# A change to a kernel

A Trainium2 kernel in raw Bass. Each change is traced through the code before it is run; then its result is given, and at the end why.

## The inputs

The reference program's inputs, by name, type and shape:

~~~text
x: float32 [16, 256, 128]
ctx_768: float32 [16, 64, 96]
L0_attn_Wqkv: float32 [384, 128]
L0_attn_Wout: float32 [128, 128]
L0_attn_bout: float32 [128]
L0_xattn_Wq: float32 [128, 128]
L0_xattn_Wk: float32 [96, 128]
L0_xattn_Wv: float32 [96, 128]
L0_xattn_Wo: float32 [128, 128]
L0_xattn_bo: float32 [128]
L0_ffn_gate_w: float32 [64, 128]
L0_ffn_gate_b: float32 [64]
L0_ffn_w1: float32 [64, 88, 128]
L0_ffn_w2: float32 [64, 128, 88]
L0_ffn_w3: float32 [64, 88, 128]
L0_ffn_ws1: float32 [176, 128]
L0_ffn_ws2: float32 [128, 176]
L0_ffn_ws3: float32 [176, 128]
L1_attn_W_qkv: float32 [128, 3072]
L1_attn_b_qkv: float32 [3072]
L1_attn_W_out: float32 [1024, 128]
L1_attn_b_out: float32 [128]
L1_xattn_Wq: float32 [128, 1024]
L1_xattn_Wk: float32 [96, 1024]
L1_xattn_Wv: float32 [96, 1024]
L1_xattn_Wo: float32 [1024, 128]
L1_xattn_bo: float32 [128]
L1_ffn_router_prob: float32 [4, 256, 4]
L1_ffn_norm_w: float32 [128]
L1_ffn_norm_b: float32 [128]
L1_ffn_q_w: float32 [128, 128]
L1_ffn_q_b: float32 [128]
L1_ffn_k_w: float32 [128, 128]
L1_ffn_k_b: float32 [128]
L1_ffn_v_w: float32 [128, 128]
L1_ffn_v_b: float32 [128]
L1_ffn_o_w: float32 [128, 128]
L1_ffn_o_b: float32 [128]
~~~

## The kernel

This version passes the check below. Parts that the changes do not touch are left out, as marked.

~~~python
import numpy as np
import concourse.bass as bass
from concourse import mybir
from contextlib import ExitStack
FP32 = mybir.dt.float32
BF16 = mybir.dt.bfloat16
I32 = mybir.dt.int32
U32 = mybir.dt.uint32
ALU = mybir.AluOpType
ACT = mybir.ActivationFunctionType
AX = mybir.AxisListType
SEQS, T, D = 16, 256, 128
TOK = SEQS * T
CTX, DC = 64, 96
E, TOPK, CAP = 64, 6, 64
FI = 88
EPS = 1e-5
ROUNDS = CAP // 8
XW = D + E
BIG = 3.0e38
AB = (0, 1)
ITERS = SEQS // 2
class Attn:
    def __init__(self, name, heads, dh, ctx=False, causal=None, scale=None):
        self.name, self.heads, self.dh, self.ctx, self.causal = name, heads, dh, ctx, causal
        self.scale = scale
        self.big = dh == 64
        self.per = 32 // dh if not self.big else 0
        self.keys = CTX if ctx else T
# ... lines 30 to 34 left out
NESTED = [(e, D >> e) for e in range(4)]
S_STEPS = {L0: [(jp, kind) for jp in range(2) for kind in ("low", "high0", "high1")],
           L0X: [0], L1: list(range(8)), L1X: [0, 1],
           L1F: [(jp, qtile) for jp in range(2) for qtile in range(2)]}
ROUNDS_T = {L0: 4, L0X: 1, L1: 4, L1X: 2, L1F: 2}
def woven(*rows):
    spread = [((n + 0.5) / len(row), r, step) for r, row in enumerate(rows) for n, step in enumerate(row)]
    return [step for _, _, step in sorted(spread, key=lambda x: x[:2])]
def context_steps(a, s):
    return [("K", a, s, 0), ("CK", a, s, 0), ("V", a, s, 0)]
def project_steps(a, s):
    st = lambda kind, *n: [(kind, a, s, i) for i in n]
    scores = len(S_STEPS[a])
    if a is L1:
        out = st("Q", 0, 1) + st("C", 0) + st("S", 0, 1, 2, 3)
    elif a is L1X:
        out = st("S", 0, 1)
    elif a is L0X:
        out = st("Q", 0) + st("C", 0) + st("S", 0)
    else:
        out = st("Q", 0) + st("C", 0) + st("S", 0) + st("V", 0) + st("S", *range(1, scores))
    return out + st("N", 0)
def head_steps(a, s):
    out = []
    for g in range(ROUNDS_T[a]):
        out += [("T", a, s, g, k) for k in range(2 if a is L1 else 1)]
        if g:
            out.append(("P", a, s, g - 1))
    return out + [("P", a, s, ROUNDS_T[a] - 1)]
def tail_steps(a, s, meanwhile=()):
    if a.big:
        out = [("D", a, s, 0), *meanwhile, ("B", a, s, 0), ("B", a, s, 1), ("W", a, s, 0), ("W", a, s, 1)]
    else:
        out = [("A1", a, s, 0), *meanwhile, ("A2", a, s, 0), ("W", a, s, 0)]
    return out + [("L", a, s, 0)]
def fold_steps():
    return [("KA", "X", 0, i) for i in range(4)] + [("VW", "X", s, i) for s in AB for i in range(2)]
def phase1_streams():
    main = lambda s: project_steps(L0, s) + head_steps(L0, s) + tail_steps(L0, s)
    cross = lambda s: (context_steps(L0X, s) + [("XT", L0X, s, 0)] + project_steps(L0X, s) + head_steps(L0X, s)
                       + tail_steps(L0X, s))
    router = lambda s: ([("XT", "R", s, 0)] + [(k, "R", s, 0) for k in ("R1", "RN", "R2", "R3")]
                        + ([("RL", "R", s, i) for i in range(4)] if s == 1 else []))
    return [main(s) for s in AB] + [cross(s) for s in AB] + [router(s) for s in AB] + [fold_steps()]
def early_steps(s):
    st = lambda kind, *n: [(kind, L1, s, i) for i in n]
    return [("XT", L1, s, 0)] + st("K", 0, 1, 2, 3) + st("Q", 2, 3) + st("C", 1) + st("S", 4, 5, 6, 7)
def phase3_streams():
    front = lambda s: [("Z", "F", s, 0), ("Y", "F", s, 0), ("L", "F", s, 0)] + early_steps(s)
    values = lambda s: [("V", L1, s, i) for i in range(4)]
    main = lambda s: (project_steps(L1, s) + head_steps(L1, s)
                      + tail_steps(L1, s, [("CK", L1X, s, 0)])
                      + [("XT", L1X, s, 0)] + project_steps(L1X, s) + head_steps(L1X, s) + tail_steps(L1X, s)
                      + [("XT", L1F, s, 0)] + project_steps(L1F, s) + head_steps(L1F, s) + tail_steps(L1F, s))
    return [main(s) for s in AB] + [front(s) for s in AB] + [values(s) for s in AB]
# ... lines 90 to 95 left out
def interleaved(streams, turns, aheads):
    at = [n % len(stream) for n, stream in zip(aheads, streams)]
    out = []
    for turn in turns.split():
        k = "ABCDEFG".index(turn[0])
        for _ in range(int(turn[1:] or 1)):
            out.append((streams[k][at[k]], 1 if at[k] < aheads[k] else 0))
            at[k] = (at[k] + 1) % len(streams[k])
    assert sorted(map(str, out)) == sorted(str((step, 1 if i < n else 0)) for stream, n in zip(streams, aheads)
                                           for i, step in enumerate(stream))
    return out
UNIT_BANK = (0, 2, 4, 5, 6, 7)
UNITS = len(UNIT_BANK)
RINGS = {"p1": {"Q": (0, 1), "O": (2, 3), "M": (4, 5)},
# ... lines 110 to 148 left out
def turned(steps):
    out, now = set(), None
    for step in 2 * [step for step, _ in steps]:
        own = tilings(step)
        if len(own) == 2:
            own = own[::-1] if now == own[1] else own
            (out.add if own != tilings(step) else out.discard)(step)
        now = own[-1] if own else now
    return out
# ... lines 158 to 160 left out
        self.last = [0] * UNITS
        rings = RINGS[tag]
        turn = {k: 0 for k in rings}
        for step, ahead in steps:
# ... lines 165 to 172 left out
    def same_unit(self, fill, other):
        return self.use[fill][0] == self.use[other][0]
def decoder_program(nc, inp, out):
    ctx = ExitStack()
    with ctx:
        def sb(name, shape, dt=FP32):
            return ctx.enter_context(nc.sbuf_tensor(name, shape, dt))
        def sem(name):
            return ctx.enter_context(nc.semaphore(name))
        def pair(name, shape, dt=FP32):
            return [sb(f"{name}{s}", shape, dt) for s in AB]
        flat = lambda t: t.rearrange("p a b -> p (a b)")
        xg = nc.dram_tensor("xg", [TOK, XW], FP32, kind="Internal").ap()
        zd = nc.dram_tensor("zd", [TOK * TOPK, D], FP32, kind="Internal").ap()
        xz = nc.dram_tensor("xz", [TOK, D], FP32, kind="Internal").ap()
        ad = nc.dram_tensor("ad", [SEQS * D, 1024], FP32, kind="Internal").ap()
        vd = nc.dram_tensor("vd", [SEQS * D, 1024], FP32, kind="Internal").ap()
        ident = sb("ident", [128, 128])
# ... lines 191 to 217 left out
        ws13 = w_shared[:, 0:4 * FI].rearrange("p (a b) -> p a b", a=4)
        ws2 = w_shared[0:FI, 4 * FI:4 * FI + 256].rearrange("p (a b) -> p a b", a=2)
# ... lines 220 to 325 left out
        tokens_t = [flat(x3_in[0][:, :, :])] + [w_late[:, E * FI + T * n:E * FI + T * n + T] for n in range(11)]
# ... lines 327 to 341 left out
        def fold_of(h):
            n = 8 * (h // 8) + 4 * (h % 2) + h // 2 % 4
            return fold_k[n // 6][0:DC, 128 * (n % 6):128 * (n % 6) + 128]
        psum = ctx.enter_context(nc.psum_tensor("psum", [128, 8, 512], FP32))
# ... lines 346 to 393 left out
        LAYERS = {"p1": (L0, L0X), "p3": (L1, L1X, L1F)}
        CASTS_K = {L1: 1, L1X: 2, L1F: 3}
        plan = {"p1": interleaved(phase1_streams(), TURNS1, AHEAD1),
                "p3": interleaved(phase3_streams(), TURNS3, AHEAD3)}
        def carry_wait(eng):
            eng.sem_inc(passed, 1)
# ... lines 400 to 404 left out
            def __init__(self, tag, it, later=0):
                self.tag, self.it, self.later, self.y = tag, it, later, sync[tag]
            def at(self, per, n):
                return self.it * per + (self.later * per + n)
            def unit_at(self, step, i, extra):
                b, n = ledger[self.tag].use[step, i]
                per = ledger[self.tag].per[b]
                return self.it * per + ((self.later + 1 - ledger[self.tag].ahead[step]) * per + n + extra)
            def may_fill(self, step, i=0):
                return self.free(step, i), self.unit_at(step, i, 1)
            def filled(self, step, i=0):
                return self.full(step, i), self.unit_at(step, i, 1)
            def drained(self, step, i=0):
                return self.free(step, i), self.unit_at(step, i, 2)
            def follows(self, step, other, i=0, j=0):
                return ledger[self.tag].same_unit((step, i), (other, j))
            def bank(self, step, i=0):
                return psum[:, UNIT_BANK[ledger[self.tag].use[step, i][0]], :]
            def pair(self, step, i=0):
                b = UNIT_BANK[ledger[self.tag].use[step, i][0]]
                return psum[:, b:b + 2, :]
            def full(self, step, i=0):
                return self.y.full[ledger[self.tag].use[step, i][0]]
            def free(self, step, i=0):
                return self.y.free[ledger[self.tag].use[step, i][0]]
            def count(self, steps, step):
                at, ahead = place[self.tag][step]
                body, n = self.it + self.later - ahead, 0
                for other in steps:
                    p, a = place[self.tag][other]
                    n += max(0, min(ITERS, body + a + (1 if p <= at else 0)))
                return n
            def summed(self, which, s):
                last = lambda a: ("W", a, s, 1 if a.big else 0)
                return self.count([last(a) for a in LAYERS[self.tag]], last(which))
            def normed(self, which, s):
                return self.count([("L", a, s, 0) for a in LAYERS[self.tag]], ("L", which, s, 0))
            def attn(self, a, s):
                first = lambda x: ("XT" if x is L1X else "Q", x, s, 0)
                return self.count([first(x) for x in LAYERS[self.tag]], first(a))
            def q_cast(self, a, s):
                cast = lambda x: ("XT" if x is L1X else "C", x, s, 0)
                return self.count([cast(x) for x in LAYERS[self.tag]], cast(a))
            def k_cast(self, a):
                return self.at(1, 1) if self.tag == "p1" else self.at(3, CASTS_K[a])
            def narrow(self, a, s):
                if self.tag == "p3":
                    return self.once()
                steps = {L0: ("C", L0, s, 0), L0X: ("CK", L0X, s, 0)}
                return self.count(list(steps.values()), steps[a])
            def divided(self, a, s):
                return self.once() if self.tag == "p3" else self.count([("A1", x, s, 0) for x in (L0, L0X)], ("A1", a, s, 0))
            def wide(self, a):
                return self.at(2, 1 if a is L1 else 2)
            def before(self):
                return View(self.tag, self.it - 1, self.later)
            def tokens(self, s):
                return tokens_t[2 * (self.it + self.later) + s]
            def once(self):
                return self.at(1, 1)
            def first(self):
                return self.it + self.later == 0
        def previous_x(a):
            return {L0X: L0, "R": L0X, L1X: L1, L1F: L1X}[a]
        def x_source(tag, a, s):
            if a is L1:
                return x_ffn[s]
            if a == "R":
                return xs[s][:, :, 0:D]
            if a is L1F:
                return x_norm[s][:, :, :]
            return x_tok[s][:, :, :]
        def tri_queries(a):
            return 128 if a is L0 else 0
        rows64 = lambda n: slice(64 * n, 64 * n + 64)
        rows32 = lambda n: slice(32 * n, 32 * n + 32)
        def tensor_step(pe, v, step):
# ... lines 482 to 495 left out
            elif kind == "Q":
# ... lines 497 to 500 left out
                elif i == 0 and not v.follows(step, ("XT", a, s, 0)):
                    pe.wait_ge(*v.drained(("XT", a, s, 0)))
                pe.wait_ge(*v.may_fill(step))
                w = {L0: w0_qkv, L0X: wx_q, L1: w1_qkv, L1F: wf_qkv}[a]
# ... lines 505 to 512 left out
            elif kind == "K":
# ... lines 514 to 519 left out
                else:
                    if i == 0:
                        pe.wait_ge(*v.drained(("XT", a, s, 0)))
                    for j in range(2):
                        c = 8 + 2 * i + j
# ... lines 525 to 527 left out
            elif kind == "V":
                i, bank = step[3], v.bank(step)
                pe.wait_ge(*v.may_fill(step))
                if a is L1:
                    if i == 0:
                        pe.wait_ge(*v.drained(("XT", a, s, 0)))
                    t, half = i // 2, i % 2
                    last = mm(bank[:, :], xt[s][:, t * 128:(t + 1) * 128],
# ... lines 536 to 876 left out
            elif kind == "R1":
                if not v.follows(step, ("XT", "R", s, 0)):
                    pe.wait_ge(*v.drained(("XT", "R", s, 0)))
                pe.wait_ge(*v.may_fill(step))
                bank = v.bank(step)
# ... lines 882 to 901 left out
            def __init__(self, pe, v):
                self.pe, self.v, self.first, self.count = pe, v, {}, [0] * UNITS
            def leave_out(self, step):
                for i in range(len(fills(step))):
                    unit = ledger[self.v.tag].use[step, i][0]
                    if not self.count[unit]:
                        self.first[unit] = step, i
                    self.count[unit] += 1
            def pass_on(self, unit):
                if self.count[unit]:
                    self.pe.wait_ge(*self.v.may_fill(*self.first[unit]))
                    self.pe.sem_inc(self.v.y.full[unit], self.count[unit])
                    self.pe.sem_inc(self.v.y.free[unit], self.count[unit])
                    self.count[unit] = 0
            def before(self, step):
                for i in range(len(fills(step))):
                    self.pass_on(ledger[self.v.tag].use[step, i][0])
        def scalar_step(act, v, step):
# ... lines 920 to 1000 left out
            elif kind == "T":
# ... lines 1002 to 1008 left out
                for i in range(len(fills(step))):
                    act.wait_ge(*v.filled(step, i))
                    nc.scalar.activation(prob_of[a][s][:, slot + 2 * i:slot + 2 * i + 2, 0:n], v.pair(step, i)[:, :, 0:n], ACT.Exp,
                                         scale=a.scale).then_inc(v.free(step, i), 1)
            elif kind == "P":
                g = step[3]
# ... lines 1015 to 1045 left out
        def layer_norm_sums(dve, v, s, which, src):
            y = v.y
            for t in range(2):
                last = nc.vector.bn_stats(stats_of[which][s][:, t, :], src[:, t, :])
            last.then_inc(y.stats_ready[s], 1)
            dve.wait_ge(y.stats_ready[s], v.summed(which, s))
            carry_wait(dve)
            for t in range(2):
                last = nc.vector.bn_aggr(moments_of[which][s][:, t, :], stats_of[which][s][:, t, :])
            last.then_inc(y.moments_ready[s], 1)
# ... lines 1056 to 1069 left out
        def vector_step(dve, v, step):
            kind, a, s = step[0], step[1], step[2]
            y, tt = v.y, nc.vector.tensor_tensor
            if kind == "C":
# ... lines 1074 to 1078 left out
                elif a is L0 or a is L1F:
# ... lines 1080 to 1082 left out
                    tt(km[a][s], qt[s][:, 1, :].unsqueeze(1).to_broadcast([128, n, T]),
                       mine.unsqueeze(2).to_broadcast([128, n, T]), ALU.mult).then_inc(y.k_masked[s], 1)
            elif kind == "CK":
                if a is L1X:
                    dve.wait_ge(y.fold_in[s], v.at(32, 32))
                    nc.vector.tensor_copy(a_xb[s], a_x[s]).then_inc(y.k16[s], 1)
                else:
# ... lines 1090 to 1093 left out
                    tt(km[a][s], k1.to_broadcast([128, 2, CTX]),
                       slot_mask[:, 4:6].unsqueeze(2).to_broadcast([128, 2, CTX]), ALU.mult).then_inc(y.k_masked[s], 1)
            elif kind == "V" and a in (L1, L1F):
                i, bank = step[3], v.bank(step)
# ... lines 1098 to 1130 left out
            elif kind == "D":
# ... lines 1132 to 1137 left out
                for i in range(2):
# ... lines 1139 to 1141 left out
                    if i == 0:
                        split(r, part, part_cols[:, 0:1], r, ALU.mult, ALU.add).then_inc(y.r_split[s], 1)
                        dve.wait_ge(y.r_split[s], v.at(6, n + 2))
                for t in range(2):
# ... lines 1146 to 1148 left out
            elif kind == "B":
# ... lines 1150 to 1154 left out
                else:
                    unit = flat(prob[s][:, 2 * i:2 * i + 2, :])
                tt(unit, unit, flat(v.pair(step)), ALU.mult).then_inc(v.free(step), 1)
            elif kind == "A1":
                dve.wait_ge(*v.filled(step))
# ... lines 1160 to 1164 left out
                tt(dst, by_head[:, :, 0:a.dh], rec_of[a][s][:, 0:n].unsqueeze(2).to_broadcast([128, n, a.dh]),
                   ALU.mult).then_inc(v.free(step), 1)
            elif kind == "W" and (step[3] or not a.big):
                step = ("W", a, s, 0)
                dve.wait_ge(*v.filled(step))
                dve.wait_ge(y.res_ready[s], v.attn(a, s))
                tt(summed_of[a][s], v.bank(step)[:, 0:256].rearrange("p (t d) -> p t d", t=2), res_of[a][s],
                   ALU.add).then_inc(v.free(step), 1)
                dve.wait_ge(*v.drained(step))
                layer_norm_sums(dve, v, s, a, summed_of[a][s])
            elif kind == "L":
# ... lines 1176 to 1187 left out
                else:
                    if a is L0 and not v.first():
                        dve.wait_ge(*v.before().drained(("XT", L0X, s, 0)))
                        dve.wait_ge(y.res_ready[s], v.before().attn(L0X, s))
                    layer_norm_apply(dve, v, s, a, summed_of[a][s], x_tok[s])
            elif kind == "R1":
# ... lines 1194 to 1197 left out
                dve.wait_ge(y.r_link[s], v.at(7, 1))
                nc.vector.tensor_scalar(c[:, 0:2], c[:, 4:6], -1.0, None, ALU.mult).then_inc(y.r_neg[s], 1)
            elif kind == "RN":
                link = [1]
                if v.first():
                    dve.wait_ge(weights1_in, 16 * len(loads1))
                def linked(ins):
                    link[0] += 1
                    ins.then_inc(y.r_link[s], 1)
                    dve.wait_ge(y.r_link[s], v.at(7, link[0]))
                    carry_wait(dve)
# ... lines 1209 to 1225 left out
            elif kind == "R3":
# ... lines 1227 to 1231 left out
                dve.wait_ge(zeroed, 24 * 16)
                tt(new, v.bank(step)[rows, 0:256], token_key[rows, :], ALU.add).then_inc(v.free(step), 1)
                dve.wait_ge(*v.drained(step))
                tt(new, new, r_maskt[s][rows, :], ALU.mult).then_inc(y.r_keyed[s], 1)
                nc.vector.tensor_scalar(token_key[rows, :], token_key[rows, :], -16.0 * T, None, ALU.add).then_inc(
                    y.key_moved[s], 1)
            elif kind == "RL":
# ... lines 1239 to 1256 left out
            elif kind == "Z":
# ... lines 1258 to 1260 left out
                nc.vector.tensor_reduce(x_sum[s], routed[s].rearrange("p t k d -> p t d k"), axis=AX.X,
                                        op=ALU.add).then_inc(y.f_link[s], 1)
            elif kind == "Y":
                dve.wait_ge(y.f_link[s], v.at(3, 1))
                dve.wait_ge(y.x_in[s], v.at(16, 16))
                tt(x_ffn[s][:, :, :], x_sum[s], x3_in[s][:, :, :], ALU.add).then_inc(y.f_link[s], 1)
                dve.wait_ge(y.f_link[s], v.at(3, 2))
                for t in range(2):
                    last = nc.vector.bn_stats(stats_f[s][:, t, :], x_ffn[s][:, t, :])
                last.then_inc(y.f_link[s], 1)
                dve.wait_ge(y.f_link[s], v.at(3, 3))
                carry_wait(dve)
                for t in range(2):
                    last = nc.vector.bn_aggr(moments_f[s][:, t, :], stats_f[s][:, t, :])
                last.then_inc(y.f_moments_ready[s], 1)
        def pool_step(pool, v, step):
            kind, a, s = step[0], step[1], step[2]
            y = v.y
            if kind == "Y":
                pool.wait_ge(y.f_moments_ready[s], v.once())
                nc.gpsimd.tensor_tensor(rstd_f[s][:, :], moments_f[s][:, :, 1], eps[:, 0:2], ALU.add).then_inc(
                    y.f_rstd_ready[s], 1)
                pool.wait_ge(y.f_rstd_ready[s], v.at(2, 1))
                nc.gpsimd.tensor_tensor(rstd_f[s][:, :], rstd_f[s][:, :], power[:, 0:2], ALU.pow).then_inc(
                    y.f_rstd_ready[s], 1)
            if kind == "W" and (step[3] or not a.big):
# ... lines 1287 to 1289 left out
                if a is L1X:
                    nc.gpsimd.tensor_tensor(rstd_of[which][s][:, 2:4], moments_of[which][s][:, :, 1], scale_v[:, 0:2], ALU.mult).then_inc(
                        y.scaled[s], 1)
                    pool.wait_ge(y.scaled[s], v.once())
                    nc.gpsimd.tensor_tensor(rstd_of[which][s][:, 2:4], rstd_of[which][s][:, 2:4], eps[:, 2:4], ALU.add)
                nc.gpsimd.tensor_tensor(rstd_of[which][s][:, 0:2], moments_of[which][s][:, :, 1], eps[:, 0:2], ALU.add).then_inc(
                    y.eps_added[s], 1)
                pool.wait_ge(y.eps_added[s], v.summed(which, s))
                nc.gpsimd.tensor_tensor(rstd_of[which][s][:, 0:n], rstd_of[which][s][:, 0:n], power[:, 0:n], ALU.pow).then_inc(
                    y.rstd_ready[s], 1)
            if kind == "Q" and step[3] == 0 or (kind, a) == ("XT", L1X):
# ... lines 1301 to 1310 left out
                if a is L1F:
                    add(res_of[a][s], src, bias, ALU.add).then_inc(y.once_added[s], 1)
                    pool.wait_ge(y.once_added[s], v.once())
                    bias = res_of[a][s]
                add(res_of[a][s], src, bias, ALU.add).then_inc(y.res_ready[s], 1)
        def load1(sp, seq, s):
            row = lambda name: inp[name][bass.ds(seq, 1), :, :]
            sp.dma_start(x_in[s], row("x").rearrange("o (t p) d -> p (o t) d", p=128)).then_inc(p1.x_in[s], 16)
            sp.dma_start(xt_in[s], row("xT").rearrange("o d t -> d (o t)")).then_inc(p1.x_in[s], 16)
        def load_context(sp, y, seq, s):
            sp.dma_start(ctx_t[s][:, :, :], inp["ctxT2"][bass.ds(seq, 1), :, :].rearrange(
                "o d (a k) -> d (o a) k", a=2)).then_inc(y.ctx_in[s], 16)
        def load_fold_context(sp, it):
            sp.dma_start(ctx_f[:, :, :], inp["ctxT2"][bass.ds(2 * it, 2), :, 0:CTX].rearrange("s d k -> d s k")).then_inc(
                p1.fold_ctx_in, 16)
        def load_fold_a(sp, seq, s):
            sp.dma_start(a_x[s], ad[bass.ds(seq * D, D), :]).then_inc(p3.fold_in[s], 16)
        def load_fold_v(sp, seq, s):
            sp.dma_start(flat(vw_x[s]), vd[bass.ds(seq * D, D), :]).then_inc(p3.fold_in[s], 16)
        def load3(sp, seq, s):
            sp.dma_start(x3_in[s][:, :, :], xz[bass.ds(seq * T, T), :].rearrange(
                "(t p) w -> p t w", p=128)).then_inc(p3.x_in[s], 16)
        def load_routed(sp, seq, s):
            sp.dma_start(routed[s].rearrange("p t k d -> p t (k d)"), zd[bass.ds(seq * T * TOPK, T * TOPK), :].rearrange(
                "(t p k) d -> p t (k d)", p=128, k=TOPK)).then_inc(p3.routed_in[s], 16)
        def transfer_step(sp, v, step, more):
# ... lines 1337 to 1364 left out
            elif kind == "Y" and more:
                sp.wait_ge(y.f_link[s], v.at(3, 1))
                load_routed(sp, seq + 2, s)
            elif kind == "Q" and a is L1 and step[3] == 0 and more:
                sp.wait_ge(*v.drained(("XT", L1, s, 0)))
                sp.wait_ge(y.res_ready[s], v.attn(L1, s))
                load3(sp, seq + 2, s)
# ... lines 1372 to 1376 left out
            def body(it, aheads, left=ITERS):
                for step, ahead in plan[tag]:
                    if ahead in aheads:
                        transfer_step(sp, View(tag, it, ahead), step, left > ahead + 1)
# ... lines 1381 to 1388 left out
        NB, CHUNKS = 8, 4
# ... lines 1390 to 1393 left out
        slot_key, slot_hi, slot_lo, x_row, z_row = [
            x_tok[0][:, 0, 32 * n:32 * n + 32].bitcast(I32) if n < 4 else x_tok[0][:, 1, 0:32].bitcast(I32) for n in range(5)]
        rows_of = lambda t, n, w: t[:, 0:n * w].rearrange("p (n w) -> p n w", w=w)
        e_x = [rows_of(t, 16, XW)[:, 8 * c:8 * c + 8, :] for t in (flat(prob[0][:, :, :]), flat(union_ab[:, :, :])) for c in AB]
        e_y = [flat(qt[c // 2][:, 4 * (c % 2):4 * (c % 2) + 4, :]).rearrange("p (n d) -> p n d", d=D) for c in range(CHUNKS)]
        e_w1 = rows_of(w_late, E, FI)
        e_w3_first = rows_of(flat(prob[1][:, :, :]), 32, FI)
        e_w3 = [e_w3_first[:, 0:16, :], e_w3_first[:, 16:32, :]] + [rows_of(flat(t[:, :, :]), 16, FI) for t in v_big]
        e_w2 = [kt[p][0:FI, :, :].rearrange("p a (b d) -> p (a b) d", d=D) for p in AB]
        e_xt = [flat(kb[p][:, :, :]).bitcast(FP32) for p in AB]
        e_h = [flat(qb[p][0:FI, :, :]).bitcast(FP32) for p in AB]
        score = [x_tok[1][:, 0, 16 * c:16 * c + 8] for c in range(CHUNKS)]
        f_act = [flat(t[0:FI, :, :]) for t in vx]
        f_hid = [t[0:FI, 0:512].rearrange("p (i t) -> p i t", i=2) for t in va]
        F_STORES = (range(0, 7), range(7, 12), range(12, 14), range(14, 16))
        BEFORE_EXPERTS = 5
        LAST_STEPS = BEFORE_EXPERTS + CHUNKS + 1
        f_store = [p for p, seqs in enumerate(F_STORES) for _ in seqs]
        XT_BANK, UP_BANKS, Y_BANK, F_BANKS, Z_BANK = 0, (2, 3, 4), 6, (1, 5), 7
        merged = sem("merged")
        sort_link = sem("sort_link")
        slots_full = sem("slots_full")
        w13_in = sem("w13_in")
        w2_in = [sem(f"w2_in{p}") for p in AB]
        gathered = [sem(f"gathered{c}") for c in range(CHUNKS)]
        scattered = sem("scattered")
        e_xt_full = sem("e_xt_full")
        e_xt_ready = sem("e_xt_ready")
        e_h_full = sem("e_h_full")
        e_act = sem("e_act")
        e_link = sem("e_link")
        e_h_ready = sem("e_h_ready")
        e_y_full = sem("e_y_full")
        e_y_ready = sem("e_y_ready")
        scores_ready = sem("scores_ready")
        f_h_full = sem("f_h_full")
        f_tanh = sem("f_tanh")
        f_link = sem("f_link")
        f_h_ready = sem("f_h_ready")
        f_z_full = sem("f_z_full")
        f_z_out = sem("f_z_out")
        f_stored = [sem(f"f_stored{p}") for p in range(4)]
        p3_ready = sem("p3_ready")
        def expert_steps():
            rest = iter(range(1, SEQS))
            def shared(n):
                out = []
                for k in [k for _, k in zip(range(n), rest)]:
                    out += [("F1", k), ("F2", k - 1)]
                return out
            out = [("F1", 0), ("merge", 0)] + shared(1) + [("slots", 0)] + shared(BEFORE_EXPERTS)
            for c in range(CHUNKS):
                beside = shared(1 if c < CHUNKS - 1 else 0)
                out += [("XT", c, 0), ("XT", c, 1)] + beside[:1] + [("UP", c), ("DOWN", c, 0)] + beside[1:] + [("DOWN", c, 1)]
            return out + shared(SEQS) + [("F2", SEQS - 1)]
        def experts_tensor(pe):
            mm = nc.tensor.matmul
            for b in range(UNITS):
                pe.wait_ge(p1.free[b], ITERS * ledger["p1"].per[b] + ledger["p1"].last[b] + 1)
            for step in expert_steps():
                kind, c = step[0], step[1]
                if kind == "merge":
                    pe.wait_ge(p1.sorted, ITERS * 2 * ROUNDS + 1)
                    for u in AB:
                        last = mm(psum[0:E, Y_BANK, CAP * u:CAP * u + CAP], ident[:, E * u:E * u + E], lists,
                                  start=True, stop=True)
                    last.then_inc(merged, 1)
                elif kind == "slots":
                    pe.wait_ge(sort_link, 2 * ROUNDS - 1)
                    for u in AB:
                        last = mm(psum[64 * u:64 * u + 64, Y_BANK, 0:32], final, ident[0:E, u:E:2], start=True, stop=True)
                    last.then_inc(slots_full, 1)
                elif kind == "F1":
                    if c:
                        pe.wait_ge(f_h_ready, c)
                    for i in range(4):
                        last = mm(psum[0:FI, F_BANKS[i // 2], 256 * (i % 2):256 * (i % 2) + 256], ws13[:, i, :], tokens_t[c],
                                  start=True, stop=True)
                        if i == 1:
                            last.then_inc(f_h_full, 1)
                    last.then_inc(f_h_full, 1)
                elif kind == "F2":
                    pe.wait_ge(f_h_ready, c + 1)
                    if c:
                        pe.wait_ge(f_z_out, c)
                    for t in range(2):
                        z, rows = psum[:, Z_BANK, 128 * t:128 * t + 128], slice(128 * t, 128 * t + 128)
                        for i in AB:
                            mm(z, f_hid[c % 2][:, i, rows], ws2[:, i, :], start=(i == 0), stop=False)
                        last = mm(z, tokens_t[c][:, rows], ident[:, :], start=False, stop=True)
                    last.then_inc(f_z_full, 1)
                elif kind == "XT":
                    if step[2] == 0:
                        pe.wait_ge(gathered[c], 16 * NB)
                    if c or step[2]:
                        pe.wait_ge(e_xt_ready, 2 * c + step[2])
                    for n in range(4):
                        last = nc.tensor.transpose(psum[:, XT_BANK, n * 128:n * 128 + 128],
                                                   e_x[c][:, 4 * step[2] + n, 0:D], ident[:, :])
                    last.then_inc(e_xt_full, 1)
                elif kind == "UP":
                    pe.wait_ge(e_xt_ready, 2 * c + 2)
                    if c == 0:
                        pe.wait_ge(w13_in, 16 * (len(raws) + 4))
                    for n in range(NB):
                        pair = 4 * c + n // 2
# ... lines 1500 to 1510 left out
                elif kind == "DOWN":
                    part = 2 * c + step[2]
                    if step[2] == 0:
                        pe.wait_ge(w2_in[c % 2], 16 * (c // 2) + 16)
                    if part:
                        pe.wait_ge(e_y_ready, part)
                    for n in range(4 * step[2], 4 * step[2] + 4):
                        if n % 2 == 0:
                            pe.wait_ge(e_h_ready, 4 * c + n // 2 + 1)
                        for u in AB:
                            o = n * 128 + 64 * u
                            last = mm(psum[64 * u:64 * u + 64, Y_BANK, (n % 4) * 128:(n % 4) * 128 + 128],
                                      e_h[c % 2][:, o:o + 64], e_w2[c % 2][:, 2 * n + u, :], start=True, stop=True)
                    last.then_inc(e_y_full, 1)
        def experts_scalar(act):
            for step in expert_steps():
                kind, c = step[0], step[1]
                if kind == "F1":
                    act.wait_ge(f_h_full, 2 * c + 1)
                    nc.scalar.activation(f_act[c % 2], psum[0:FI, F_BANKS[0], :], ACT.Tanh, scale=0.5).then_inc(f_tanh, 1)
                elif kind == "F2":
                    act.wait_ge(f_z_full, c + 1)
                    nc.scalar.copy(tokens_t[c], psum[:, Z_BANK, 0:256]).then_inc(f_z_out, 1)
                elif kind == "XT":
                    act.wait_ge(e_xt_full, 2 * c + step[2] + 1)
                    nc.scalar.copy(e_xt[c % 2][:, 512 * step[2]:512 * step[2] + 512], psum[:, XT_BANK, :]).then_inc(
                        e_xt_ready, 1)
                elif kind == "UP":
                    for q in range(4):
                        pair = 4 * c + q
                        act.wait_ge(e_h_full, pair + 1)
                        if c >= 2 and q == 0:
                            act.wait_ge(e_y_full, 2 * c - 2)
                        nc.scalar.activation(e_h[c % 2][:, 256 * q:256 * q + 256], psum[0:FI, UP_BANKS[pair % 3], 0:256],
                                             ACT.Tanh, scale=0.5).then_inc(e_act, 1)
        def prepare_tables(part):
            ms, cp, ts, fused = nc.vector.memset, nc.vector.tensor_copy, nc.vector.tensor_scalar, nc.vector.scalar_tensor_tensor
            if part == 0:
                ts(ident_add[:, :], ident[:, :], 320.0, None, ALU.mult)
                for u in AB:
                    cp(ones_x[rows64(u), :, :], ones_g[rows64(u), u, :, :])
            elif part < 3:
                s = part - 1
                for r in (0, 64):
                    for j in range(2):
                        ts(shift[s][r:r + 32, j, 0:128], ident[r:r + 32, r + 31:r + 32].to_broadcast([32, 128]), -250.0, None,
                           ALU.mult)
                ms(shift_big[s], 0.0)
            elif part == 3:
                for u in range(2):
                    cp(masks[:, u, 0:256].rearrange("p (n k) -> p n k", n=2),
                       tri_s[:, 2 * u, :].unsqueeze(1).to_broadcast([128, 2, 128]))
                ms(masks[:, :, 256:384], -250.0)
            elif part < 6:
                r = 64 * (part - 4)
                low, high = slice(r, r + 32), slice(r + 32, r + 64)
                row = ident[low, r + 31:r + 32].unsqueeze(2).to_broadcast([32, 4, 128])
                fused(sel_m[low], row, 320.0, sel_h[low, 0:4, :], ALU.mult, ALU.add)
                cp(sel_m[high], sel_h[high, 0:4, :])
        def experts_vector(dve):
            ts, fused, tt = nc.vector.tensor_scalar, nc.vector.scalar_tensor_tensor, nc.vector.tensor_tensor
            links = [0]
            def linked(ins):
                links[0] += 1
                ins.then_inc(sort_link, 1)
                dve.wait_ge(sort_link, links[0])
            for step in expert_steps():
                kind, c = step[0], step[1]
                if kind == "merge":
                    dve.wait_ge(merged, 1)
                    cur, spare = psum[0:E, Y_BANK, 0:2 * CAP], [both_b, both]
                    for r in range(ROUNDS):
                        top = final[:, 8 * r:8 * r + 8]
                        linked(nc.vector.max(top, cur))
                        if r < ROUNDS - 1:
                            nxt = spare[r % 2]
                            linked(nc.vector.match_replace(nxt, top, cur, 0.0))
                            cur = nxt
                elif kind == "slots":
                    dve.wait_ge(slots_full, 1)
                    linked(nc.vector.tensor_copy(slot_key, psum[:, Y_BANK, 0:32]))
                    ts(slot_hi, slot_key, 3, None, ALU.arith_shift_right)
                    linked(ts(slot_lo, slot_key, 7, None, ALU.bitwise_and))
                    linked(ts(slot_key, slot_hi, -1.0, float(TOK), ALU.mult, ALU.add))
                    ts(x_row, slot_key, float(TOK - 1), None, ALU.min)
                    linked(ts(slot_key, slot_key, float(TOPK), None, ALU.mult))
                    linked(tt(z_row, slot_key, slot_lo, ALU.add))
                elif kind == "F1":
                    h1, h3 = [psum[0:FI, b, :] for b in F_BANKS]
                    hid = flat(f_hid[c % 2])
                    dve.wait_ge(f_tanh, c + 1)
                    if c >= 2:
                        dve.wait_ge(f_z_full, c - 1)
                    fused(hid, f_act[c % 2], 1.0, h1, ALU.add, ALU.mult).then_inc(f_link, 1)
                    dve.wait_ge(f_link, c + 1)
                    dve.wait_ge(f_h_full, 2 * c + 2)
                    fused(hid, hid, 0.5, h3, ALU.mult, ALU.mult).then_inc(f_h_ready, 1)
                    if c >= LAST_STEPS:
                        prepare_tables(c - LAST_STEPS)
                elif kind == "XT" and step[2] == 0:
                    dve.wait_ge(gathered[c], 16 * NB)
                    for u in AB:
                        rows, first = slice(64 * u, 64 * u + 64), D + 16 * c + u
                        of = e_x[c][rows, :, :].rearrange("p n w -> p (n w)")
                        last = nc.vector.tensor_copy(score[c][rows, :], of[:, first:first + 7 * (XW + 2) + 1:XW + 2])
                    last.then_inc(scores_ready, 1)
                elif kind == "UP":
                    for q in range(4):
                        pair = 4 * c + q
                        bank = psum[0:FI, UP_BANKS[pair % 3], :]
                        h = e_h[c % 2][:, 256 * q:256 * q + 256]
                        dve.wait_ge(e_act, pair + 1)
                        fused(h, h, 1.0, bank[:, 0:256], ALU.add, ALU.mult).then_inc(e_link, 1)
                        dve.wait_ge(e_link, pair + 1)
                        fused(h, h, 0.5, bank[:, 256:512], ALU.mult, ALU.mult).then_inc(e_h_ready, 1)
                elif kind == "DOWN":
                    n = slice(4 * step[2], 4 * step[2] + 4)
                    dve.wait_ge(scores_ready, c + 1)
                    dve.wait_ge(e_y_full, 2 * c + step[2] + 1)
                    tt(e_y[c][:, n, :], psum[:, Y_BANK, :].rearrange("p (n d) -> p n d", n=4),
                       score[c][:, n].unsqueeze(2).to_broadcast([128, 4, D]), ALU.mult).then_inc(e_y_ready, 1)
        def experts_pool(pool):
            pool.wait_ge(sort_link, 2 * ROUNDS + 4)
# ... lines 1634 to 1644 left out
            for c in range(CHUNKS):
                for n in range(NB):
# ... lines 1647 to 1649 left out
                    pool.indirect_dma_start(
                        out=zd[:, :], out_offset=bass.IndirectOffsetOnAxis(ap=z_row[:, j:j + 1].bitcast(U32), axis=0),
                        in_=e_y[c][:, n, :], in_offset=None, bounds_check=TOK * TOPK - 1, oob_is_err=False,
                    ).then_inc(scattered, 16)
        def experts_transfers(sp):
            for q in AB:
                sp.wait_ge(p1.r_keyed[q], ITERS)
            sp.dma_start(e_w3_first, inp["w3T"][:, 0:32, :]).then_inc(w13_in, 16)
            for p in AB:
                sp.dma_start(e_w2[p], inp["w2T"][:, 16 * p:16 * p + 16, :]).then_inc(w2_in[p], 16)
            for p in AB:
                sp.dma_start(e_w3[2 + p], inp["w3T"][:, 32 + 16 * p:48 + 16 * p, :]).then_inc(w13_in, 16)
            for dst, name in late3:
                sp.dma_start(dst, dram(name)).then_inc(weights_in, 16)
            for step in expert_steps():
                kind, c = step[0], step[1]
                if kind == "F2":
                    sp.wait_ge(f_z_out, c + 1)
                    sp.dma_start(xz[c * T:c * T + T, :].rearrange("(t p) w -> p t w", p=128),
                                 tokens_t[c].rearrange("p (t w) -> p t w", t=2)).then_inc(f_stored[f_store[c]], 16)
                    if c == LAST_STEPS - 1:
                        sp.wait_ge(p1.fold_kept, 128 * ITERS)
                        sp.wait_ge(e_h_full, 4 * CHUNKS)
                        sp.wait_ge(f_stored[0], 16 * len(F_STORES[0]))
                        for s in AB:
                            load3(sp, s, s)
                            load_fold_a(sp, s, s)
                        load_fold_v(sp, 0, 0)
                        sp.dma_start(w1_o, dram("L1_Wout")).then_inc(weights_in, 16)
                    if c == SEQS - 4:
                        sp.wait_ge(scattered, 4 * 16 * NB)
                        for s in sorted(AB, key=lambda s: place["p3"]["Z", "F", s, 0]):
                            load_routed(sp, s, s)
                        sp.wait_ge(f_stored[1], 16 * len(F_STORES[1]))
                        load_fold_v(sp, 1, 1)
                        sp.dma_start(b1_v, dram("b1_v")).then_inc(weights_in, 16)
                elif kind == "UP" and c == 2:
                    sp.wait_ge(e_h_full, 4 * c + 4)
                    sp.dma_start(w1_qkv, dram("L1_Wqkv")).then_inc(weights_in, 16)
# ... lines 1689 to 1713 left out
        def dram(name):
            if isinstance(name, tuple):
                return inp[name[0]].rearrange("(j u e) o -> u j e o", u=2, e=16)[name[1]]
            if name in ("L1_Wout", "L1_Wo"):
                return inp[name].rearrange("(c p) o -> p c o", p=128)
            return inp[name]
# ... lines 1720 to 1756 left out
        def _(sp):
# ... lines 1758 to 1788 left out
            for p in range(4):
                sp.wait_ge(f_stored[p], 16 * len(F_STORES[p]))
            run_transfers(sp, "p3")
            for s in AB:
# ... lines 1793 to 1819 left out
        def _(pe):
            pe.wait_ge(first_in, 16)
            run_phase(pe, "p1", tensor_step, tables_tensor)
            experts_tensor(pe)
            pe.wait_ge(p3_ready, 1)
            run_phase(pe, "p3", tensor_step)
        @block.scalar
        def _(act):
            for dst, src in moved:
                act.dma_start(dst, src).then_inc(consts_in, 16)
            act.wait_ge(first_in, 16)
            nc.scalar.activation(warm[:, :], w0_qkv[:, 0:1], ACT.Exp)
            act.wait_ge(columns_set, 2)
            run_phase(act, "p1", scalar_step, tables_scalar)
            experts_scalar(act)
            act.wait_ge(p3_ready, 1)
            run_phase(act, "p3", scalar_step)
        @block.vector
        def _(dve):
# ... lines 1839 to 1867 left out
            ts(tri_t[:, 0, :], tri[:, 128:256], -250.0, None, ALU.mult)
            ts(tri_t[:, 1:4, :], tri_x[:, 1:4, 128:256], -250.0, None, ALU.mult).then_inc(masks_made, 1)
            dve.wait_ge(masks_made, 1)
            run_phase(dve, "p1", vector_step)
            experts_vector(dve)
            ms(w_shared[:, 0:4 * FI], 0.0)
            dve.wait_ge(f_z_full, SEQS - 1)
            ms(va_f[0], 1.0)
            dve.wait_ge(f_stored[2], 16 * len(F_STORES[2]))
            for s in AB:
                ms(xt_nested[s][:, :], 0.0)
            dve.wait_ge(weights_in, 16 * N3)
            dve.wait_ge(f_z_full, SEQS)
            ms(w_shared[:, 4 * FI:512], 0.0)
            ms(va_f[1], 1.0).then_inc(p3_ready, 1)
            run_phase(dve, "p3", vector_step)
        @block.gpsimd
        def _(pool):
# ... lines 1886 to 1905 left out
            for p in range(4):
                pool.wait_ge(f_stored[p], 16 * len(F_STORES[p]))
            run_phase(pool, "p3", pool_step)
def constants():
# ... lines 1910 to 1934 left out
    rows = lambda a: np.broadcast_to(a, (128, a.shape[0]))
# ... lines 1936 to 1954 left out
def kernel(**inputs):
# ... lines 1956 to 1960 left out
    for name, a in {**laid_out(given), **constants()}.items():
        a = np.ascontiguousarray(a)
        arrays[f"in_{name}"] = a
        args[name] = nc.dram_tensor(f"in_{name}", a.shape, mybir.dt.from_np(a.dtype), kind="ExternalInput").ap()
    out = nc.dram_tensor("out", (SEQS, T, D), FP32, kind="ExternalOutput").ap()
# ... lines 1966 to 1969 left out
~~~

## The check

Each version is built for the chip and then run in the instruction-level simulator with its race detector on. The run must end, and the outputs must be finite and agree with the reference within bounds. A version can fail by a data race, a semaphore race, a deadlock, NaN or inf, wrong values, a read of memory that it has not written, or a refusal by the build. The simulator fills memory that was never written with NaN and refuses most reads of bytes that still belong to an earlier tile. The race detector takes semaphore waits and drains, with what follows from them, as order. Queue order serves between TensorE's matmuls and transposes, except in the row-tile case below; on another engine it does not order a compute instruction's write after an earlier compute instruction's read, whatever the distance. It also counts as data races, when nothing orders them, two engines on one PSUM bank and 32-partition quadrant, reads included; two matmuls from different row tiles of one tiling mode into one bank and quadrant; and two Pool instructions in which different Q7 cores both read or both write the same 16 partitions, the cores being counted from each operand's start partition. A wait on an engine's compute instruction covers its earlier compute instructions. Most reads of SBUF or PSUM bytes last written under another tensor's name are refused, padding included.

## Change 1, to the kernel above

~~~diff
--- before.py
+++ after.py
@@ -1406,10 +1406,10 @@
         f_act = [flat(t[0:FI, :, :]) for t in vx]
         f_hid = [t[0:FI, 0:512].rearrange("p (i t) -> p i t", i=2) for t in va]
         F_STORES = (range(0, 7), range(7, 12), range(12, 14), range(14, 16))
-        BEFORE_EXPERTS = 5
-        LAST_STEPS = BEFORE_EXPERTS + CHUNKS + 1
+        TWOS_END = 8
+        LAST_STEPS = TWOS_END + CHUNKS - 2
         f_store = [p for p, seqs in enumerate(F_STORES) for _ in seqs]
-        XT_BANK, UP_BANKS, Y_BANK, F_BANKS, Z_BANK = 0, (2, 3, 4), 6, (1, 5), 7
+        XT_BANK, UP_BANKS, Y_BANK, F_BANKS, Z_BANK = 0, (2, 3, 4), 6, ((1, 5), (2, 3)), 7
         merged = sem("merged")
         sort_link = sem("sort_link")
         slots_full = sem("slots_full")
@@ -1435,17 +1435,19 @@
         f_stored = [sem(f"f_stored{p}") for p in range(4)]
         p3_ready = sem("p3_ready")
         def expert_steps():
-            rest = iter(range(1, SEQS))
+            rest = iter([(0, 1), (1, 1)] + [(c, 2) for c in range(2, TWOS_END, 2)] + [(c, 1) for c in range(TWOS_END, SEQS)])
+            last = [next(rest)]
             def shared(n):
                 out = []
                 for k in [k for _, k in zip(range(n), rest)]:
-                    out += [("F1", k), ("F2", k - 1)]
+                    out += [("F1", *k), ("F2", *last[0])]
+                    last[0] = k
                 return out
-            out = [("F1", 0), ("merge", 0)] + shared(1) + [("slots", 0)] + shared(BEFORE_EXPERTS)
+            out = [("F1", *last[0]), ("merge", 0)] + shared(1) + [("slots", 0)] + shared((TWOS_END - 2) // 2)
             for c in range(CHUNKS):
-                beside = shared(1 if c < CHUNKS - 1 else 0)
+                beside = shared(1 if c < CHUNKS - 2 else 0)
                 out += [("XT", c, 0), ("XT", c, 1)] + beside[:1] + [("UP", c), ("DOWN", c, 0)] + beside[1:] + [("DOWN", c, 1)]
-            return out + shared(SEQS) + [("F2", SEQS - 1)]
+            return out + shared(SEQS) + [("F2", *last[0])]
         def experts_tensor(pe):
             mm = nc.tensor.matmul
             for b in range(UNITS):
@@ -1466,22 +1468,24 @@
                 elif kind == "F1":
                     if c:
                         pe.wait_ge(f_h_ready, c)
-                    for i in range(4):
-                        last = mm(psum[0:FI, F_BANKS[i // 2], 256 * (i % 2):256 * (i % 2) + 256], ws13[:, i, :], tokens_t[c],
-                                  start=True, stop=True)
-                        if i == 1:
-                            last.then_inc(f_h_full, 1)
-                    last.then_inc(f_h_full, 1)
+                    for j in range(step[2]):
+                        for i in range(4):
+                            last = mm(psum[0:FI, F_BANKS[j][i // 2], 256 * (i % 2):256 * (i % 2) + 256], ws13[:, i, :],
+                                      tokens_t[c + j], start=True, stop=True)
+                            if i == 1 and step[2] == 1:
+                                last.then_inc(f_h_full, 1)
+                    last.then_inc(f_h_full, 1 if step[2] == 1 else 4)
                 elif kind == "F2":
-                    pe.wait_ge(f_h_ready, c + 1)
                     if c:
                         pe.wait_ge(f_z_out, c)
-                    for t in range(2):
-                        z, rows = psum[:, Z_BANK, 128 * t:128 * t + 128], slice(128 * t, 128 * t + 128)
-                        for i in AB:
-                            mm(z, f_hid[c % 2][:, i, rows], ws2[:, i, :], start=(i == 0), stop=False)
-                        last = mm(z, tokens_t[c][:, rows], ident[:, :], start=False, stop=True)
-                    last.then_inc(f_z_full, 1)
+                    for j in range(step[2]):
+                        pe.wait_ge(f_h_ready, c + j + 1)
+                        for t in range(2):
+                            z, rows = psum[:, Z_BANK, 256 * j + 128 * t:256 * j + 128 * t + 128], slice(128 * t, 128 * t + 128)
+                            for i in AB:
+                                mm(z, f_hid[(c + j) % 2][:, i, rows], ws2[:, i, :], start=(i == 0), stop=False)
+                            last = mm(z, tokens_t[c + j][:, rows], ident[:, :], start=False, stop=True)
+                    last.then_inc(f_z_full, step[2])
                 elif kind == "XT":
                     if step[2] == 0:
                         pe.wait_ge(gathered[c], 16 * NB)
@@ -1526,11 +1530,13 @@
             for step in expert_steps():
                 kind, c = step[0], step[1]
                 if kind == "F1":
-                    act.wait_ge(f_h_full, 2 * c + 1)
-                    nc.scalar.activation(f_act[c % 2], psum[0:FI, F_BANKS[0], :], ACT.Tanh, scale=0.5).then_inc(f_tanh, 1)
+                    for j in range(step[2]):
+                        act.wait_ge(f_h_full, 2 * c + (1 if step[2] == 1 else 4))
+                        nc.scalar.activation(f_act[(c + j) % 2], psum[0:FI, F_BANKS[j][0], :], ACT.Tanh, scale=0.5).then_inc(f_tanh, 1)
                 elif kind == "F2":
-                    act.wait_ge(f_z_full, c + 1)
-                    nc.scalar.copy(tokens_t[c], psum[:, Z_BANK, 0:256]).then_inc(f_z_out, 1)
+                    act.wait_ge(f_z_full, c + step[2])
+                    for j in range(step[2]):
+                        nc.scalar.copy(tokens_t[c + j], psum[:, Z_BANK, 256 * j:256 * j + 256]).then_inc(f_z_out, 1)
                 elif kind == "XT":
                     act.wait_ge(e_xt_full, 2 * c + step[2] + 1)
                     nc.scalar.copy(e_xt[c % 2][:, 512 * step[2]:512 * step[2] + 512], psum[:, XT_BANK, :]).then_inc(
@@ -1596,15 +1602,17 @@
                     linked(ts(slot_key, slot_key, float(TOPK), None, ALU.mult))
                     linked(tt(z_row, slot_key, slot_lo, ALU.add))
                 elif kind == "F1":
-                    h1, h3 = [psum[0:FI, b, :] for b in F_BANKS]
-                    hid = flat(f_hid[c % 2])
-                    dve.wait_ge(f_tanh, c + 1)
-                    if c >= 2:
-                        dve.wait_ge(f_z_full, c - 1)
-                    fused(hid, f_act[c % 2], 1.0, h1, ALU.add, ALU.mult).then_inc(f_link, 1)
-                    dve.wait_ge(f_link, c + 1)
-                    dve.wait_ge(f_h_full, 2 * c + 2)
-                    fused(hid, hid, 0.5, h3, ALU.mult, ALU.mult).then_inc(f_h_ready, 1)
+                    for j in range(step[2]):
+                        k = c + j
+                        h1, h3 = [psum[0:FI, b, :] for b in F_BANKS[j]]
+                        hid = flat(f_hid[k % 2])
+                        dve.wait_ge(f_tanh, k + 1)
+                        if k >= 2:
+                            dve.wait_ge(f_z_full, k - 1)
+                        fused(hid, f_act[k % 2], 1.0, h1, ALU.add, ALU.mult).then_inc(f_link, 1)
+                        dve.wait_ge(f_link, k + 1)
+                        dve.wait_ge(f_h_full, 2 * c + 2 * step[2])
+                        fused(hid, hid, 0.5, h3, ALU.mult, ALU.mult).then_inc(f_h_ready, 1)
                     if c >= LAST_STEPS:
                         prepare_tables(c - LAST_STEPS)
                 elif kind == "XT" and step[2] == 0:
@@ -1664,9 +1672,10 @@
             for step in expert_steps():
                 kind, c = step[0], step[1]
                 if kind == "F2":
-                    sp.wait_ge(f_z_out, c + 1)
-                    sp.dma_start(xz[c * T:c * T + T, :].rearrange("(t p) w -> p t w", p=128),
-                                 tokens_t[c].rearrange("p (t w) -> p t w", t=2)).then_inc(f_stored[f_store[c]], 16)
+                    for k in range(c, c + step[2]):
+                        sp.wait_ge(f_z_out, k + 1)
+                        sp.dma_start(xz[k * T:k * T + T, :].rearrange("(t p) w -> p t w", p=128),
+                                     tokens_t[k].rearrange("p (t w) -> p t w", t=2)).then_inc(f_stored[f_store[k]], 16)
                     if c == LAST_STEPS - 1:
                         sp.wait_ge(p1.fold_kept, 128 * ITERS)
                         sp.wait_ge(e_h_full, 4 * CHUNKS)
~~~

### Trace

1. Hunks in order.
 - Constants: `TWOS_END = 8` replaces `BEFORE_EXPERTS`. `LAST_STEPS` is 8 + 4 - 2 = 10, and was 5 + 4 + 1 = 10. `F_BANKS` becomes `((1, 5), (2, 3))`.
 - `expert_steps`: F1 and F2 steps carry a width of 1 or 2, `last[0]` gives the lagging F2, and `beside` is filled for c = 0 and 1 only.
 - `experts_tensor`: F1 loops over j, with `f_h_full` raised by 4 at the end of a pair. F2 loops over j in `Z_BANK` columns 256j, with `f_z_full` raised by `step[2]`.
 - `experts_scalar`: loops over j for `f_act`, `f_tanh`, `tokens_t` and `f_z_out`.
 - `experts_vector`: F1 loops over k = c + j, using `f_hid[k % 2]`, `f_link` and `f_h_ready`.
 - `experts_transfers`: one store per token of an F2 step.

2. The step list by hand. `rest` yields (0,1), (1,1), (2,2), (4,2), (6,2), (8,1), …, (15,1), and `last` takes (0,1). `zip(range(n), rest)` exhausts the range first, so no item is lost.
 - Before the chunks: F1(0), merge, F1(1), F2(0), slots, then `shared(3)`: F1(2,2), F2(1), F1(4,2), F2(2,2), F1(6,2), F2(4,2).
 - Chunk 0: `shared(1)` is [F1(8,1), F2(6,2)], giving XT(0,0), XT(0,1), F1(8), UP(0), DOWN(0,0), F2(6,2), DOWN(0,1).
 - Chunk 1 has F1(9) and F2(8). Chunks 2 and 3 have none.
 - Tail: F1(10), F2(9), …, F1(15), F2(14), F2(15). Tokens 0 to 15 each appear once in F1 and once in F2.

3. Counts of `f_h_full`. F1(0) and F1(1) bring 2 and 4. F1(2,2) adds 4, making 8. ACT waits for 2·2 + 4 = 8, and DVE for 2·2 + 2·2 = 8. F1(8) starts from 16, its i == 1 matmul makes 17, and ACT waits for 2·8 + 1 = 17. The numbers agree.

4. Are increments of 4 and 2 on a matmul legal? The Trainium skill's overview lists compute semaphores as stepping by 1. The printed passing code raises semaphores by `self.count[unit]` through `sem_inc`, which is a different instruction. Nothing printed shows a builder check on the step of `then_inc`, so a refusal remains possible but unshown.

5. PSUM for the pair. Banks 2 and 3 belong to `UP_BANKS`. Before the expert steps, PE waits on every `p1.free[b]`, so phase 1 has let go of them. F1(2,2) waits `f_h_ready` ≥ 2 and F1(4,2) waits for 4. Each such count follows the DVE reads of both banks and, through `f_tanh`, the ACT read. F1(8) waits `f_h_ready` ≥ 8, which covers token 7's reads of banks 2 and 3 before UP(0) writes there. The reuse is ordered.

6. Within a pair, does ACT collide with PE? ACT waits for the increment on the pair's last matmul, so every F1 write has landed. While DVE reads bank 1 or 5 for k = 2, ACT may read bank 2 for k = 3; DVE touches bank 2 only after `f_tanh` ≥ 4. Different banks are in use at each moment.

7. `Z_BANK`: columns 0–255 for j = 0 and 256–511 for j = 1 fill exactly 512 fp32, one bank. A later start clears the bank's written bits, as the PSUM page says. Each 128-column group, however, finishes its three matmuls before the next group starts, so no partial sum is overwritten. ACT waits `f_z_full` ≥ c + 2 before copying, so no read meets the j = 1 writes. The next F2 waits `f_z_out` ≥ c: F2(4,2) waits for 4, after both copies of F2(2,2).

8. `f_hid` has two buffers, and DVE guards each reuse with `dve.wait_ge(f_z_full, k - 1)`. The early pairs:
 - k = 2 needs 1, from F2(0). k = 3 needs 2, from F2(1), which PE issues right after F1(2,2) and which needs only `f_h_ready` ≥ 2 and `f_z_out` ≥ 1.
 - k = 4 needs 3. F2(2,2) raises 2 to 4 after `f_h_ready` reaches 3 and 4. k = 5 needs 4, from the same increment.
 - k = 6 needs 5 and k = 7 needs 6; F2(4,2) raises 4 to 6. PE reaches it directly after F1(6,2).
 These trips all make progress, and `f_h_ready` reaches 8.

9. Does k = 8 make progress as well? PE waits `f_h_ready` ≥ 8 and issues F1(8). DVE reaches F1(8), passes `f_tanh` ≥ 9, and then waits `f_z_full` ≥ 7. The count is 1 + 1 + 2 + 2 = 6. Only F2(6,2) raises it further, to 8.
 In PE's order, F2(6,2) stands after UP(0) and DOWN(0,0), because `beside[:1]` puts only the F1 before `("UP", c)` and `beside[1:]` comes after `("DOWN", c, 0)`.

10. Can PE pass DOWN(0,0) while DVE is held? Its printed loop starts at n = 0 with `pe.wait_ge(e_h_ready, 4 * c + n // 2 + 1)`, which is `e_h_ready` ≥ 1.
 The only printed increment of `e_h_ready` is the second `fused` in DVE's UP branch. DVE walks the same `expert_steps()`, so UP(0) follows F1(8) on DVE, and F1(8) is still held at `f_z_full` ≥ 7. ACT may finish its tanh and raise `e_act`, but it cannot raise `e_h_ready`.
 The cycle is: DVE F1(8) waits for PE F2(6,2), behind PE DOWN(0,0), which waits for DVE UP(0), behind DVE F1(8). Lines 1500 to 1510 of UP are left out; an extra wait there could only stop PE sooner.

11. Is this cycle new? Before the change, chunk 0 held F1(7), whose guard is `f_z_full` ≥ 6, meaning tokens 0 to 5. F2(5) was already issued beside F1(6), ahead of the chunks, so that guard was met without F2(6). With a pair as the lagging F2, tokens 6 and 7 are both outstanding when F1(8) needs token 6's buffer back. The lag grew from one token to two, while `f_hid` still has two buffers.

12. Remaining places. The SP side stores k = c to c + step[2] - 1 after `f_z_out` ≥ k + 1, into `f_stored[f_store[k]]`, so each semaphore still receives its number of stores. The tests `c == LAST_STEPS - 1` (9) and `c == SEQS - 4` (12) fall on single steps. `prepare_tables` is reached with parts 0 to 5 as before. `tokens_t[c]` is overwritten only after its F2 matmuls are counted. No reused byte was found unordered up to the stall.

13. Weighing. The buffers and banks are ordered up to token 7. The circular wait at F1(8), DOWN(0,0) and F2(6,2) rests wholly on printed waits and on engine program order, so it occurs on every schedule. The step of 4 on a matmul is only a possible refusal. The forecast is a hang in the expert stage, with DVE, PE and all later engines stopped.

Verdict before the run: it deadlocks (chance of passing: 3 in 100).

### Result

The version deadlocked.

~~~text
DeadlockException: Deadlock detected!
simulate(): machine quiescent with 50 timeline(s) still parked — deadlock:
  core 0 I-16925: parked on SemWait { wait: SyncWait { sync_type: semaphore, id: 232, ant_name: Some("e_h_full"), wait_mode: sem_ge_imm, wait_value: Some(4), wait_reg: None }, receive_overhead_ns: 8 }
  core 0 I-20471: parked on SemWait { wait: SyncWait { sync_type: semaphore, id: 243, ant_name: Some("f_z_full"), wait_mode: sem_ge_imm, wait_value: Some(7), wait_reg: None }, receive_overhead_ns: 7 }
[cut]
~~~

## Trying a fix

Steps 9 and 10 found it: `f_z_full` at 7 is DVE's wait in F1(8), with the count at 6; `e_h_full` at 4 is likely ACT in UP(0), pair 3, a left-out PE wait perhaps holding UP itself. F2(6,2) must precede UP(0).

~~~diff
--- before.py
+++ after.py
@@ -1447,5 +1447,5 @@
             for c in range(CHUNKS):
                 beside = shared(1 if c < CHUNKS - 2 else 0)
-                out += [("XT", c, 0), ("XT", c, 1)] + beside[:1] + [("UP", c), ("DOWN", c, 0)] + beside[1:] + [("DOWN", c, 1)]
+                out += [("XT", c, 0), ("XT", c, 1)] + beside[:2 - c] + [("UP", c), ("DOWN", c, 0)] + beside[2 - c:] + [("DOWN", c, 1)]
             return out + shared(SEQS) + [("F2", *last[0])]
         def experts_tensor(pe):
~~~

In chunk 0 PE now issues F1(8) and F2(6,2) before UP(0). F2(6,2) needs only `f_h_ready` 8 and `f_z_out` 6, both from earlier steps, so `f_z_full` reaches 8 and DVE passes 7. F1(9) then needs 8, already there. All engines walk the same list, and chunk 1 keeps its order. The remaining risk is an ordering fault behind the stall, in left-out transfers or in the steps of 2 and 4; none is visible, so a pass is likely. Chance of passing: 85 in 100.

The patched version passed the check.

The run confirms that the wait for 7 can now be met. It tests no chip, where the patched version was not run. The patch cures the fault and gives up F2(6,2)'s place between the two DOWN steps of chunk 0.

"All engines walk the same list" is false: `experts_pool` loops over `range(CHUNKS)`. "Must precede UP(0)" is too strong: F1(8) could follow DOWN(0,0), so long as PE still waited for `f_h_ready` 8 before UP(0), since F1(8)'s wait for that count is what step 5 relies on to keep UP(0) off banks 2 and 3 while token 7 is read. The PE wait inside UP is guessed.

## Why change 1 failed

The deciding rule comes from the code: each of the engines in the cycle walks `expert_steps()` in order, so a buffer guard has to be met by steps that their own engine can reach without waiting for work that stands behind the held one. Before the change, a lag of one token within two buffers protected these lines.

A chip would hang too. The Trainium skill's page on debugging hangs names unsatisfiable semaphore waits as a cause (not run).

The trace in hindsight. The forecast was right, and steps 9 and 10 decided it.

Step 10's "behind PE DOWN(0,0)" and step 13's "at F1(8), DOWN(0,0) and F2(6,2)" likely name the wrong PE stop: the parked `e_h_full` wait suggests that PE was still in UP(0). Step 10 allowed for this by noting that the left-out UP lines could stop PE sooner. The cycle through DVE's F1(8) is the same.

The patched version keeps the increments of 4 and 2 on a matmul, so step 4's doubt about a refusal by the build is settled. It says nothing about the chip.

To carry over. When a lagging step in a software pipeline is widened to a pair but its buffers stay at two, recount each buffer guard against the increments that the other engines can reach while it holds its own, especially where other work is placed between the paired steps.
